# A change to a kernel

A Trainium2 kernel in raw Bass. Each change is traced through the code before it is run; then its result is given, and at the end why.

## The inputs

From the reference program:

~~~python
kernel_name = 'mk_xattn_ffn_d2_seqx_r2_41bdc3'
~~~

The reference program's inputs, by name, type and shape:

~~~text
x: float32 [8, 512, 512]
ctx_1024: float32 [8, 512, 512]
L0_xattn_Wq: float32 [512, 512]
L0_xattn_bq: float32 [512]
L0_xattn_Wk: float32 [512, 512]
L0_xattn_bk: float32 [512]
L0_xattn_Wv: float32 [512, 512]
L0_xattn_bv: float32 [512]
L0_xattn_Wo: float32 [512, 512]
L0_xattn_bo: float32 [512]
L0_ffn_Wc: float32 [512, 32, 4]
L0_ffn_bc: float32 [32, 4]
L0_ffn_W1: float32 [32, 4, 512, 32]
L0_ffn_b1: float32 [32, 4, 32]
L0_ffn_W2: float32 [32, 4, 512, 32]
L0_ffn_b2: float32 [32, 4, 512]
L1_xattn_igate_kernel: float32 [1536, 8]
L1_xattn_igate_bias: float32 [8]
L1_xattn_fgate_kernel: float32 [1536, 8]
L1_xattn_fgate_bias: float32 [8]
L1_ffn_W1: float32 [2048, 512]
L1_ffn_b1: float32 [2048]
L1_ffn_W2: float32 [512, 2048]
L1_ffn_b2: float32 [512]
~~~

## The kernel

This version passes the check below. Parts that the changes do not touch are left out, as marked.

~~~python
import numpy as np
import concourse.bass as bass
from concourse import mybir
from contextlib import ExitStack
F32 = mybir.dt.float32
BF16 = mybir.dt.bfloat16
F32R = mybir.dt.float32r
I32 = mybir.dt.int32
I16 = mybir.dt.int16
ALU = mybir.AluOpType
ACT = mybir.ActivationFunctionType
AX = mybir.AxisListType
P = 128
B, S, D = 8, 512, 512
T = S // P
C = D // P
LN_EPS = 1e-5
H0, DH0 = 16, 32
EXP, SETS, F = 32, 4, 32
# ... lines 20 to 48 left out
class Banks:
    def __init__(self, ctx, sems, nc, name, n, jobs, before=0):
        self.n = n
        self.before = [len(range(k, before, n)) for k in range(n)]
        self.per = [len(range(k, jobs, n)) for k in range(n)]
        self.t = [ctx.enter_context(nc.psum_tensor(f"{name}{k}", [P, 512], F32)) for k in range(n)]
        self.full = [sems.make(f"{name}_full{k}") for k in range(n)]
        self.free = [sems.make(f"{name}_free{k}") for k in range(n)]
    def bank(self, j):
        return self.t[j % self.n]
    def base(self, b, j):
        return 0 if b is None else b * self.per[j % self.n] + self.before[j % self.n]
    def wait_free(self, eng, b, j):
        eng.wait_ge(self.free[j % self.n], self.base(b, j) + (j // self.n + 1))
    def wait_full(self, eng, b, j):
        eng.wait_ge(self.full[j % self.n], self.base(b, j) + (j // self.n + 1))
    def wait_read(self, eng, b, j):
        eng.wait_ge(self.free[j % self.n], self.base(b, j) + (j // self.n + 2))
    def give_ahead(self, eng):
        for k in range(self.n):
            eng.sem_inc(self.free[k], 1)
class Chain:
    def __init__(self, eng, sem, b, per, before=0):
        self.eng, self.sem, self.b, self.per, self.before, self.n = eng, sem, b, per, before, 0
    def step(self, ins, apart=False):
        self.n += 1
        ins.then_inc(self.sem, 1)
        self.eng.wait_ge(self.sem, self.b * self.per + (self.before + self.n))
        if apart:
            self.n += 1
            self.eng.sem_inc(self.sem, 1)
    def close(self):
        assert self.n == self.per, (self.n, self.per)
def make_identity(nc, pool, sem, ident):
    nc.gpsimd.memset(ident[:, :], 0.0).then_inc(sem, 1)
# ... lines 84 to 86 left out
class Ring(Banks):
    def wait_free(self, eng, base, j):
        eng.wait_ge(self.free[j % self.n], base + (j // self.n + 1))
    def wait_full(self, eng, base, j):
        eng.wait_ge(self.full[j % self.n], base + (j // self.n + 1))
    def wait_read(self, eng, base, j):
        eng.wait_ge(self.free[j % self.n], base + (j // self.n + 2))
ROOT_STEPS = 12
def inverse_root(nc, step, dst, src, eps, value, square, parts=range(4)):
# ... lines 96 to 103 left out
class Norm:
    def __init__(self, ctx, sems, nc, name):
        self.nc = nc
        sb = lambda n, shape: ctx.enter_context(nc.sbuf_tensor(f"{name}_{n}", shape, F32))
        self.stats, self.mv, self.rstd = sb("stats", [P, T, 6]), sb("mv", [P, T, 2]), sb("rstd", [P, T])
        self.value, self.square = sb("value", [P, T]), sb("square", [P, T])
    def tile_stats(self, src, t):
        return self.nc.vector.bn_stats(self.stats[:, t, :], src[:, t, :])
    def moments(self, dve, chain, last):
        chain.step(last, apart=True)
        for t in range(T):
            last = self.nc.vector.bn_aggr(self.mv[:, t, :], self.stats[:, t, :])
        chain.step(last, apart=True)
    def scale(self, chain, parts=range(4)):
        inverse_root(self.nc, chain.step, self.rstd[:, :], self.mv[:, :, 1], LN_EPS, self.value[:, :], self.square[:, :], parts)
    def tile_result(self, src, dst, t):
        return self.nc.vector.tensor_scalar(dst[:, t, :], src[:, t, :], self.mv[:, t, 0:1], self.rstd[:, t:t + 1],
                                            ALU.subtract, ALU.mult)
    def on_vector(self, dve, chain, src, dst):
        for t in range(T):
            last = self.tile_stats(src, t)
        self.moments(dve, chain, last)
        self.scale(chain)
        for t in range(T):
            last = self.tile_result(src, dst, t)
        return last
def attention_phase(nc, sems, A, scratch, pool_stack_in):
    ctx = ExitStack()
    sb = lambda name, shape, dt=F32: ctx.enter_context(nc.sbuf_tensor("a_" + name, shape, dt))
    sem = lambda name: sems.make("a_" + name)
    tiled = lambda d: d.rearrange("b (t p) d -> b p t d", p=P)
    UNITS = H0 * T
    ALL = B * UNITS
    HM = P // DH0
    GROUPS = H0 // HM
    SCALE = DH0 ** -0.5
# ... lines 140 to 145 stand in the diff
    tile_of = lambda U: U % UG // HM
    head_of = lambda U: U % UNITS // UG * HM + U % HM
    PRODUCTS = ((0, 1, "Q", 1, 0), (4, 1, "K", 2, 0), (8, 1, "Q", 2, 0), (12, 1, "O", 0, -1), (16, 1, "O", 1, -1),
# ... lines 149 to 160 stand in the diff
    STEPS = ALL + PERM_AT + 2
    jobs = {k: n for n, k in enumerate(FIRST_PRODUCTS)}
    entries = {k: n for n, k in enumerate(FIRST_TURNS)}
    product_at = {g: [] for g in range(STEPS)}
    product_ended = {g: [] for g in range(-1, STEPS)}
    turn_at = {g: [] for g in range(STEPS)}
    for g in range(STEPS):
        if 1 <= g <= ALL:
            entries["P", g - 1] = len(entries)
        b, u = divmod(g, UNITS)
        for first, per, kind, n, off in PRODUCTS:
# ... lines 172 to 177 left out
        for at, kind, n, off in TURNS:
# ... lines 179 to 182 left out
    with ctx:
        w = {k: sb(k, [P, C, D]) for k in ("Wq", "Wk", "Wv", "Wo")}
        wc = sb("wc", [P, C, ES])
        biases = sb("biases", [P, 3, C])
        bq, bk, bv = (biases[:, k, :] for k in range(3))
        bo = sb("bo", [P, D])
        bc = sb("bc", [P, 1])
        tie, tie_i = sb("tie", [P, TG]), sb("tie_i", [P, TG])
# ... lines 191 to 203 stand in the diff
        rsumT = sb("rsumT", [P, S])
        attnT = sb("attnT", [P, 2, C, S])
        logit = sb("logit", [P, GB, TG])
        gmax = sb("gmax", [P, GB])
# ... lines 208 to 211 left out
        wscale, rscale = sb("wscale", [P, 2]), sb("rscale", [P, 2])
        norm0, norm1 = Norm(ctx, sems, nc, "a_norm0"), Norm(ctx, sems, nc, "a_norm1")
        work = Ring(ctx, sems, nc, "a_work", 2, 2)
        score = Ring(ctx, sems, nc, "a_score", 3, 3)
        turn = Ring(ctx, sems, nc, "a_turn", 2, 2)
        mix = Ring(ctx, sems, nc, "a_mix", 1, 1)
        loaded = sem("loaded")
        w_in = {k: sem(k + "_in") for k in w}
        x_in, x1_in, xs_read = sem("x_in"), sem("x1_in"), sem("xs_read")
        c_in = [sem(f"c_in{k}") for k in range(2)]
# ... lines 222 to 228 stand in the diff
        wide_ready = sem("wide_ready")
        x1_ready, x1_stored = sem("x1_ready"), sem("x1_stored")
        xn1_ready, xn1_stored = sem("xn1_ready"), sem("xn1_stored")
        permT_ready, permT_stored = sem("permT_ready"), sem("permT_stored")
        perm_stored = sem("perm_stored")
        dve_chain, pool_const = sem("dve_chain"), sem("pool_const")
        tie_ready, wq_ready, bo_ready, bo_full = (sem(n) for n in ("tie_ready", "wq_ready", "bo_ready", "bo_full"))
        bias_in, w_first = sem("bias_in"), {k: sem(k + "_first") for k in ("Wq", "Wk")}
        sp_parted, pe_parted, act_parted = sem("sp_parted"), sem("pe_parted"), sem("act_parted")
# ... lines 238 to 241 left out
        def stack_parts(eng, kind, M):
            b, m = divmod(M, GROUPS)
            if M >= 2:
                score.wait_full(eng, 0, (M - 1) * UG - 1)
            work.wait_read(eng, 0, jobs[kind, b, m])
            for i, part in enumerate({"K": KEY_PARTS, "Q": QUERY_PARTS}[kind]):
                for g in range(HM):
                    eng.dma_start(stack[kind][i * DH0:(i + 1) * DH0, M % 2, g, :].bitcast(F32),
                                  parts[kind][g * DH0:(g + 1) * DH0, part, :].bitcast(F32)).then_inc(stack_in[kind][M % 2], 16)
# ... lines 251 to 257 stand in the diff
                sp.dma_start(cT[:, 0], A["ctx_T"][0]).then_inc(c_in[0], 16)
                sp.dma_start(w["Wk"][:, :, 0:P], A["L0_xattn_Wk"].rearrange("(c p) n -> p c n", p=P)[:, :, 0:P]).then_inc(w_first["Wk"], 16)
                sp.dma_start(w["Wv"][:, :, :], A["L0_xattn_Wv"].rearrange("(c p) n -> p c n", p=P)).then_inc(w_in["Wv"], 16)
                sp.dma_start(w["Wk"][:, :, P:D], A["L0_xattn_Wk"].rearrange("(c p) n -> p c n", p=P)[:, :, P:D]).then_inc(w_in["Wk"], 16)
                sp.dma_start(w["Wo"][:, :, :], A["L0_xattn_Wo"].rearrange("(c p) n -> p c n", p=P)).then_inc(w_in["Wo"], 16)
                sp.dma_start(cT[:, 1], A["ctx_T"][1]).then_inc(c_in[1], 16)
                stack_parts(sp, "K", 0)
                stack_parts(sp, "K", 1)
                for b in range(B):
# ... lines 267 to 270 left out
                    if b > 0:
                        sp.wait_ge(x1_ready, b)
                        sp.dma_start(tiled(scratch["x1"])[b - 1], x1[:, :, :]).then_inc(x1_stored, 16)
                        sp.wait_ge(xn1_ready, b)
                        sp.dma_start(tiled(scratch["xn1"])[b - 1], xn1[:, :, :]).then_inc(xn1_stored, 16)
                    if b + 1 < B:
                        stack_parts(sp, "K", (b + 1) * GROUPS)
                    if b > 0:
                        sp.wait_ge(permT_ready, b)
                        sp.dma_start(scratch["permT"][b - 1], logit[:, :, :].rearrange("p g t -> p (g t)")).then_inc(permT_stored, 16)
                sp.wait_ge(x1_ready, B)
                sp.dma_start(tiled(scratch["x1"])[B - 1], x1[:, :, :]).then_inc(x1_stored, 16)
                sp.wait_ge(xn1_ready, B)
                sp.dma_start(tiled(scratch["xn1"])[B - 1], xn1[:, :, :]).then_inc(xn1_stored, 16)
                sp.wait_ge(permT_ready, B)
                sp.dma_start(scratch["permT"][B - 1], logit[:, :, :].rearrange("p g t -> p (g t)")).then_inc(permT_stored, 16)
                for stored in (x1_stored, xn1_stored, permT_stored, perm_stored):
                    sp.wait_ge(stored, 16 * B)
# ... lines 289 to 291 left out
            def _(pool):
                for ring in (work, score, turn, mix):
                    ring.give_ahead(pool)
                make_identity(nc, pool, pool_const, ident)
                nc.gpsimd.iota(tie_i[:, :], [[1, TG]], base=0, channel_multiplier=0,
                               allow_small_or_imprecise_dtypes=True).then_inc(tie_ready, 1)
                for tile, fill in ((one, 1.0), (up, ROUND), (down, -ROUND)):
                    nc.gpsimd.memset(tile[:, :], fill).then_inc(pool_const, 1)
                stack_parts(pool, "Q", 0)
# ... lines 301 to 306 stand in the diff
                        last = nc.gpsimd.tensor_tensor(x1[:, t, :], x1[:, t, :], bo[:, :], ALU.add)
                    last.then_inc(res_ready, 1)
                    if b + 1 < B:
                        stack_parts(pool, "Q", (b + 1) * GROUPS)
            @block.scalar
            def _(act):
                act.dma_start(xs[:, :, :], tiled(A["x"])[0]).then_inc(x_in, 16)
# ... lines 314 to 319 stand in the diff
                def turned(kind, b, n):
# ... lines 321 to 326 stand in the diff
                        dst = rsumT[:, :]
                    elif kind == "PM":
# ... lines 329 to 338 stand in the diff
                        return
                    j = jobs[kind, b, n]
                    work.wait_full(act, 0, j)
                    src = work.bank(j)[:, :]
                    if kind == "V":
                        nc.scalar.copy(v[:, b % 2, n, :], src).then_inc(work.free[j % 2], 1)
                    else:
                        if b or n:
                            wait_stack(act, kind, b * GROUPS + n - 1)
                        nc.scalar.activation(parts[kind][:, 0, :], src, ACT.Identity,
                                             bias={"K": bk, "Q": bq}[kind][:, n:n + 1]).then_inc(hi_ready, 1)
                def exponentials(U):
                    act.wait_ge(max_ready, U + 1)
                    if U >= 4:
                        turn.wait_full(act, 0, entries["P", U - 4])
# ... lines 354 to 359 stand in the diff
                    elif w > PIECES:
                        act.wait_ge(w_rounded, 4 * (w - PIECES))
                    act.dma_start(weights[:, :, :].rearrange("p k n -> p (k n)"), A["ffn_W"][w % PIECES]).then_inc(weights_in, 16)
# ... lines 363 to 367 left out
                def scale_weights(w, k):
# ... lines 369 to 372 left out
                    nc.scalar.activation(weights[:, k, :], weights[:, k, :], ACT.Identity, bias=up[:, :],
                                         scale=rscale[:, h:h + 1]).then_inc(w_scaled, 1)
# ... lines 375 to 380 left out
                def store_weights(w, k):
                    n = w - PIECES
                    act.wait_ge(w_rounded, 4 * n + k + 1)
                    act.dma_start(scratch["W"][n, :, k * 512:(k + 1) * 512], rounded[:, :]).then_inc(w_stored, 16)
                act.wait_ge(pool_const, 5)
                act.wait_ge(bias_in, 16)
                nc.scalar.mul(bq[:, :], bq[:, :], SCALE).then_inc(wq_ready, 1)
                act.wait_ge(w_first["Wq"], 16)
                nc.scalar.mul(w["Wq"][:, :, 0:P], w["Wq"][:, :, 0:P], SCALE).then_inc(wq_ready, 1)
                act.wait_ge(wq_ready, 2)
# ... lines 391 to 403 stand in the diff
                for g in range(STEPS):
                    b, u = divmod(g, UNITS)
                    if g < ALL:
                        exponentials(g)
                    if 1 <= g <= ALL and g % 2 == 1:
                        probs_out(nc.scalar.copy, act, g - 1)
# ... lines 410 to 413 left out
                    for job in product_ended[g - 1]:
                        product_out(*job)
                    piece, r = divmod(g, PIECE_UNITS)
                    k, rest = divmod(r - PIECE_AT, PIECE_STEP)
                    if piece < 2 * PIECES and 0 <= k < 4:
                        if rest == 0:
                            (sum_weights if piece < PIECES else scale_weights)(piece, k)
                        if rest == 2 and piece >= PIECES:
# ... lines 422 to 427 stand in the diff
                        if piece + 1 < 2 * PIECES:
                            load_weights(piece + 1)
                    if u == 26 and b + 2 < B:
                        act.wait_ge(xs_read, b + 2)
                        act.dma_start(xs[:, :, :], tiled(A["x"])[b + 2]).then_inc(x_in, 16)
                        work.wait_full(act, 0, jobs["K", b, GROUPS - 1])
                        act.dma_start(cT[:, b % 2], A["ctx_T"][b + 2]).then_inc(c_in[b % 2], 16)
                    if u == 44 and b < B:
# ... lines 436 to 438 left out
                        act.sem_inc(act_parted, 1)
                        act.dma_start(x1[:, :, :], tiled(A["x"])[b]).then_inc(x1_in, 16)
                    if u == PERM_AT and b >= 1:
                        turn.wait_read(act, 0, entries["PM", b - 1, 0])
                        act.dma_start(scratch["perm"].rearrange("(b t) p e -> b p t e", t=T)[b - 1], perm[:, :, :]).then_inc(perm_stored, 16)
            @block.vector
            def _(dve):
                dve.wait_ge(tie_ready, 1)
                nc.vector.tensor_scalar(tie[:, :], tie_i[:, :], 1e-6 / (TG - 1), None, ALU.mult).then_inc(tie_ready, 1)
                dve.wait_ge(tie_ready, 2)
                chain = Chain(dve, dve_chain, 0, 0)
                def low(kind, b, n):
                    j = jobs[kind, b, n]
# ... lines 452 to 457 stand in the diff
                                            negate=True).then_inc(max_ready, 1)
                def widen(M):
                    heads = slice(M % GROUPS * HM, M % GROUPS * HM + HM)
                    score.wait_read(dve, 0, M * UG + UG - 1)
                    chain.step(nc.vector.reciprocal(rsum[:, :, :], sums[:, heads, :]))
                    if M > 0:
                        turn.wait_full(dve, 0, entries["R", (M - 1) // GROUPS, (M - 1) % GROUPS])
                    nc.vector.tensor_copy(rwide[:, :, :, :], rsum[:, :, :].rearrange("p h t -> p t h").unsqueeze(3)
                                          .to_broadcast([P, T, HM, DH0])).then_inc(wide_ready, 1)
                def scale_mixed(M):
                    b, m = divmod(M, GROUPS)
                    turn.wait_read(dve, 0, entries["R", b, m])
                    mix.wait_full(dve, 0, M)
                    nc.vector.tensor_tensor(attnT[:, b % 2, m, :], mix.bank(M)[:, :], rsumT[:, :], ALU.mult).then_inc(mix.free[0], 1)
                def add_residual(b, t):
                    j = jobs["O", b, t]
                    if t == 0:
                        dve.wait_ge(res_ready, b + 1)
                    work.wait_full(dve, 0, j)
                    nc.vector.tensor_tensor(x1[:, t, :], work.bank(j)[:, :], x1[:, t, :], ALU.add).then_inc(work.free[j % 2], 1)
                    work.wait_read(dve, 0, j)
                    return norm1.tile_stats(x1, t)
                def choose(b):
# ... lines 481 to 484 left out
                    nc.vector.scalar_tensor_tensor(
                        logit[:, :, :], work.bank(j)[:, :].rearrange("p (g t) -> p g t", g=GB), bc[:, 0:1],
                        tie[:, :].unsqueeze(1).to_broadcast([P, GB, TG]), ALU.add, ALU.add).then_inc(work.free[j % 2], 1)
# ... lines 488 to 495 left out
                def weight_scales():
                    j = entries["SUM", SUM_BATCH, 0]
                    turn.wait_full(dve, 0, j)
                    nc.vector.tensor_scalar(wscale[:, :], turn.bank(j)[:, 0:2], 1.0 / (HID * D), 1e-5, ALU.mult, ALU.max).then_inc(turn.free[j % 2], 1)
                    turn.wait_read(dve, 0, j)
                    dve.sem_inc(rscale_ready, 1)
                    nc.vector.reciprocal(rscale[:, :], wscale[:, :]).then_inc(rscale_ready, 1)
                def clip_weights(w, k):
# ... lines 504 to 512 stand in the diff
                for g in range(STEPS):
                    b, u = divmod(g, UNITS)
                    if g + 1 < ALL:
                        maximum(g + 1)
                    if 1 <= g <= ALL and g % 2 == 0:
                        probs_out(nc.vector.tensor_copy, dve, g - 1)
                    if g > 0:
                        for job in product_ended[g - 2]:
                            if job[0] in ("K", "Q"):
# ... lines 522 to 529 left out
                    for job in product_ended[g - 1]:
                        if job[0] == "O":
                            last = add_residual(*job[1:])
                            if job[2] == T - 1:
                                norm1.moments(dve, chain, last)
                                dve.sem_inc(x1_ready, 1)
                    if b + 1 < B:
                        if u == STATS_AT:
                            dve.wait_ge(x_in, (b + 1) * 16 + 16)
                        if STATS_AT <= u < STATS_AT + T:
# ... lines 540 to 553 stand in the diff
                        if u == 39:
                            if b >= 2:
                                dve.wait_ge(xn1_stored, (b - 1) * 16)
                        if u in (40, 41):
                            for t in (2 * (u - 40), 2 * (u - 40) + 1):
                                last = norm1.tile_result(x1, xn1, t)
                        if u == 41:
                            chain.step(last)
# ... lines 562 to 565 left out
                    k, rest = divmod(r - PIECE_AT, PIECE_STEP)
# ... lines 567 to 573 left out
            def _(pe):
                pe.wait_ge(pool_const, 5)
                def scores(U):
                    M, t, g = group_of(U), tile_of(U), U % HM
                    if U % UG == 0:
                        wait_stack(pe, "K", M)
                        pe.sem_inc(pe_parted, 1)
                        wait_stack(pe, "Q", M)
                    score.wait_free(pe, 0, U)
                    nc.tensor.matmul(score.bank(U)[:, :], stack["Q"][:, M % 2, g, t * P:(t + 1) * P], stack["K"][:, M % 2, g, :],
                                     start=True, stop=True).then_inc(score.full[U % 3], 1)
                def turn_probs(U):
                    j = entries["P", U]
                    score.wait_read(pe, 0, U)
                    turn.wait_free(pe, 0, j)
                    for k in range(T):
                        last = nc.tensor.transpose(turn.bank(j)[:, k * P:(k + 1) * P], prob[:, U % 4, k * P:(k + 1) * P], ident[:, :])
                    last.then_inc(turn.full[j % 2], 1)
                def mix_values(q):
                    M, t = q // T, q % T
                    b = M // GROUPS
                    if t == 0:
                        mix.wait_free(pe, 0, M)
                        if M == 0:
                            pe.wait_ge(bo_ready, 1)
                            pe.sem_inc(pe_parted, 1)
                        if M % GROUPS == 0:
                            work.wait_read(pe, 0, jobs["V", b, T - 1])
                        pe.sem_inc(pe_parted, 1)
                    for U in (q * HM + HM - 2, q * HM + HM - 1):
                        turn.wait_read(pe, 0, entries["P", U])
                    cols = slice(t * P, (t + 1) * P)
                    for k in range(T):
# ... lines 607 to 613 stand in the diff
                    j = entries[kind, b, n]
                    cols = slice(n * P, (n + 1) * P)
                    if kind == "SUM":
                        turn.wait_free(pe, 0, j)
                        pe.wait_ge(w_total, 1)
# ... lines 619 to 633 stand in the diff
                    for t in range(T):
                        last = nc.tensor.transpose(turn.bank(j)[:, t * P:(t + 1) * P], src_of(t), ident[:, :])
                    last.then_inc(turn.full[j % 2], 1)
                def product(kind, b, n, steps):
# ... lines 638 to 647 stand in the diff
                            pe.sem_inc(pe_parted, 1)
                        if kind == "O" and n == 0:
                            mix.wait_read(pe, 0, b * GROUPS + GROUPS - 1)
                        work.wait_free(pe, 0, j)
                    lhsT_of, rhs_of = {"K": (lambda c: w["Wk"][:, c, cols], lambda c: cT[:, b % 2, c, :]),
                                       "Q": (lambda c: w["Wq"][:, c, cols], lambda c: xT[:, c, :]),
                                       "V": (lambda c: cT[:, b % 2, c, cols], lambda c: w["Wv"][:, c, :]),
                                       "O": (lambda c: attnT[:, b % 2, c, cols], lambda c: w["Wo"][:, c, :]),
                                       "L": (lambda c: wc[:, c, :], lambda c: attnT[:, b % 2, c, :])}[kind]
                    for c in steps:
                        last = nc.tensor.matmul(work.bank(j)[:, :], lhsT_of(c), rhs_of(c), start=c == 0, stop=c == C - 1)
                    if C - 1 in steps:
                        last.then_inc(work.full[j % 2], 1)
                pe.wait_ge(w_first["Wk"], 16)
                product("K", 0, 0, range(C))
# ... lines 663 to 676 stand in the diff
                for g in range(STEPS):
                    if g + AHEAD < ALL:
                        scores(g + AHEAD)
# ... lines 680 to 686 stand in the diff
                    for job in turn_at[g]:
                        turn_tiles(*job)
                    if g == 1:
                        pe.wait_ge(w_in["Wo"], 16)
                        pe.wait_ge(loaded, 16 * N_LOADS)
                        pe.wait_ge(bias_in, 16)
                        pe.sem_inc(pe_parted, 1)
# ... lines 694 to 697 left out
def experts_phase(nc, sems, A, scratch):
    ctx = ExitStack()
    sb = lambda name, shape, dt=F32: ctx.enter_context(nc.sbuf_tensor("b_" + name, shape, dt))
    sem = lambda name: sems.make("b_" + name)
# ... lines 702 to 704 left out
    CW = CH * P
    NE = 4
    GROUPS = EXP // NE
# ... lines 708 to 713 left out
    with ctx:
# ... lines 715 to 717 left out
        xn = sb("xn", [P, 2, T, CW])
# ... lines 719 to 726 left out
        work = Ring(ctx, sems, nc, "b_work", 6, 6)
# ... lines 728 to 737 left out
        sp_parted, pe_parted, act_parted = (sem(n) for n in ("sp_parted", "pe_parted", "act_parted"))
        with nc.Block() as block:
            @block.sync
            def _(sp):
                res_d = scratch["res"].rearrange("g (e s) d -> e g s d", s=SETS)
                perm_d = scratch["perm"].rearrange("(b t) p e -> b p t e", t=T)
                def load_rows(h, b):
# ... lines 745 to 749 left out
                    sp.dma_start(xn[:, m % 2], tiled(scratch["xn1"])[b, :, :, h * CW:(h + 1) * CW]).then_inc(xn_in[m % 2], 16)
# ... lines 751 to 939 left out
def tail_phase(nc, sems, A, scratch, out):
    ctx = ExitStack()
    sb = lambda name, shape, dt=F32: ctx.enter_context(nc.sbuf_tensor("c_" + name, shape, dt))
    sem = lambda name: sems.make("c_" + name)
# ... lines 944 to 949 left out
    FG = 32
# ... lines 951 to 1051 left out
    def items(order):
        first, period, rest = order
        for kind, n, m in first:
# ... lines 1055 to 1059 left out
        for kind, n, off in rest:
            yield kind, B + off, n
    job, count = {}, {"work": 0, "mix": 0, "ff": 0}
    for kind, m, n in items(PE_ORDER):
# ... lines 1064 to 1066 left out
    with ctx:
        ident, identb = sb("ident", [P, P]), sb("identb", [P, P], BF16)
# ... lines 1069 to 1075 left out
        wscale = sb("wscale", [P, 2])
# ... lines 1077 to 1080 left out
        xn = sb("xn", [P, T, D])
        xT, cT = sb("xT", [P, C, S]), sb("cT", [P, C, S])
# ... lines 1083 to 1098 left out
        mv, rstd = [sb(f"mv{k}", [P, T, 2]) for k in range(2)], [sb(f"rstd{k}", [P, T]) for k in range(2)]
# ... lines 1100 to 1108 left out
        work = Ring(ctx, sems, nc, "c_work", 3, 3)
# ... lines 1110 to 1118 left out
        xn_ready, xT_ready = sem("xn_ready"), sem("xT_ready")
# ... lines 1120 to 1135 left out
        dve_chain, act_chain, pool_chain = sem("dve_chain"), sem("act_chain"), sem("pool_chain")
        identb_ready, gkv_ready = sem("identb_ready"), sem("gkv_ready")
        pe_parted, pool_parted, sp_parted, dve_parted, act_parted = (
            sem(n) for n in ("pe_parted", "pool_parted", "sp_parted", "dve_parted", "act_parted"))
# ... lines 1140 to 1142 left out
        cols = lambda t: slice(t * P, (t + 1) * P)
# ... lines 1144 to 1146 left out
        def wait_full(eng, kind, m, n, k=0):
            ring = {"work": work, "mix": mix, "ff": ff}[BANKS_OF[kind][0]]
            ring.wait_full(eng, 0, job[kind, m, n] + k)
        def wait_read(eng, kind, m, n, k=0):
            ring = {"work": work, "mix": mix, "ff": ff}[BANKS_OF[kind][0]]
            ring.wait_read(eng, 0, job[kind, m, n] + k)
        with nc.Block() as block:
# ... lines 1154 to 1240 left out
            def _(pool):
# ... lines 1242 to 1247 left out
                chain = Chain(pool, pool_chain, 0, 0)
# ... lines 1249 to 1312 left out
            def _(act):
# ... lines 1314 to 1322 left out
                chain = Chain(act, act_chain, 0, 0)
# ... lines 1324 to 1348 left out
                def normalize(k, m):
# ... lines 1350 to 1356 left out
                    for t in range(T):
                        nc.scalar.activation(xn[:, t, :], x[:, m % NX, t, :], ACT.Identity, bias=nmr[k][:, t:t + 1],
                                             scale=rstd[k][:, t:t + 1]).then_inc((xn_ready, xh_ready)[k], 1)
                def round_tokens(m):
                    act.wait_ge(xr_ready, m + 1)
                    for t in range(T):
                        nc.scalar.activation(xn[:, t, :], xn[:, t, :], ACT.Identity, bias=rndo[:, :],
                                             scale=xr[:, t:t + 1]).then_inc(xround_ready, 1)
# ... lines 1365 to 1377 left out
                def logs(m):
                    if m > 0:
                        wait_full(act, "ROWS", m - 1, 0)
                    row = gate_rows[:, 0, :]
# ... lines 1382 to 1405 left out
                def round_hidden(f, t):
                    act.wait_ge(hscale_ready, f * T + t + 1)
                    nc.scalar.activation(hidden(f, t), hidden(f, t), ACT.Identity, bias=rndo[:, :],
                                         scale=hr[:, t:t + 1]).then_inc(hround_ready, 1)
# ... lines 1410 to 1449 left out
            def _(dve):
# ... lines 1451 to 1455 left out
                chain = Chain(dve, dve_chain, 0, 0)
# ... lines 1457 to 1461 left out
                def tile_stats(k, m, t):
                    return nc.vector.bn_stats(stats[k][:, t, :], x[:, m % NX, t, :])
                def moments(k, m):
                    if m > 0:
                        dve.wait_ge((xn_ready, xh_ready)[k], m * T)
                    for t in range(T):
                        last = nc.vector.bn_aggr(mv[k][:, t, :], stats[k][:, t, :])
                    step(last)
                    seed(k, m, mv[k][:, :, 1], LN_EPS, value[k][:, :], rstd[k][:, :])
# ... lines 1471 to 1481 left out
                def rows(m):
                    row = lambda k: gate_rows[:, k, :]
# ... lines 1484 to 1509 left out
                def columns(m):
# ... lines 1511 to 1517 left out
                    turned = work.bank(j)[:, 0:3 * P].rearrange("p (a t h) -> p a t h", a=3, h=FG)
# ... lines 1519 to 1651 left out
            def _(pe):
# ... lines 1653 to 1663 left out
                def scatter(m, t):
# ... lines 1665 to 1677 left out
                    for part in (b2h, b2l):
                        last = nc.tensor.matmul(bank[:, :], permT[:, t * P:(t + 1) * P], part[:, :], start=False, stop=part is b2l,
                                                skip_group_check=True)
# ... lines 1681 to 1685 left out
                def gates(m):
# ... lines 1687 to 1691 left out
                    for part, src in ((gkv, cT), (gk, xT)):
                        if src is xT:
                            pe.wait_ge(xT_ready, (m + 1) * C)
                        for c in range(C):
                            for k in range(2):
                                for t in range(T):
                                    last = nc.tensor.matmul(bank[t * FG:(t + 1) * FG, k * P:(k + 1) * P], part[:, c, k, :], src[:, c, cols(t)],
                                                            start=src is cT and c == 0 and k == 0, stop=src is xT and c == C - 1,
                                                            skip_group_check=True)
# ... lines 1701 to 1730 left out
                def pair_mix(m, p):
                    j = job["MIX", m, p]
                    for k in range(2):
                        wait_read(pe, "SCO", m, p, k)
                        mix.wait_free(pe, 0, j + k)
                        pe.sem_inc(pe_parted, 1)
# ... lines 1737 to 1741 left out
                    for i in range(1, T):
                        for k in range(2):
                            last = nc.tensor.matmul(mix.bank(j + k)[:, i * DV:(i + 1) * DV], xg[half(k), p % 2, cols(i - 1)],
                                                    state[half(k), p % 2, i - 1, :], start=False, stop=True, skip_group_check=True)
                            if i == T - 1:
                                last.then_inc(mix.full[(j + k) % 2], 1)
# ... lines 1748 to 1752 left out
                def up(f, t):
                    if t == 0:
# ... lines 1755 to 1758 left out
                        pe.sem_inc(pe_parted, 1)
                    for k in range(UP_JOBS):
# ... lines 1761 to 1765 left out
                        last.then_inc(ff.full[j % 3], 1)
# ... lines 1767 to 1770 left out
                def down(f, t):
                    for k in range(HT_JOBS):
                        wait_read(pe, "HT", f, t, k)
                    pe.sem_inc(pe_parted, 1)
# ... lines 1775 to 1778 left out
                    last.then_inc(ff.full[j % 3], 1)
# ... lines 1780 to 1799 left out
                        turn_hidden(m, n)
                    else:
                        down(m, n)
def build(nc, A, out):
# ... lines 1804 to 1810 stand in the diff
            attention_phase(nc, sems, A, scratch, pool_stack_in)
        with Semaphores(nc) as sems:
            experts_phase(nc, sems, A, scratch)
        with Semaphores(nc) as sems:
            tail_phase(nc, sems, A, scratch, out)
INPUTS = ["x", "ctx_1024", "L0_xattn_Wq", "L0_xattn_Wk", "L0_xattn_Wv", "L0_xattn_Wo", "L0_xattn_bo", "L0_ffn_Wc", "L0_ffn_bc", "L0_ffn_b2",
          "L1_ffn_b1", "L1_ffn_b2"]
def laid_out(inputs):
    ctx, w1, b1, w2 = (inputs[k] for k in ("ctx_1024", "L0_ffn_W1", "L0_ffn_b1", "L0_ffn_W2"))
    up, down = inputs["L1_ffn_W1"], inputs["L1_ffn_W2"]
    NE, PASSES = 4, 2
    kernels, biases = np.zeros((P, 3 * C, 2, 32), np.float32), np.zeros((T, 32, 2), np.float32)
    for k, gate in enumerate(("i", "f")):
        kernels[:, :, k, 0:H1] = inputs[f"L1_xattn_{gate}gate_kernel"].reshape(3 * C, P, H1).transpose(1, 0, 2)
        biases[:, 0:H1, k] = inputs[f"L1_xattn_{gate}gate_bias"]
    return {
# ... lines 1827 to 1832 stand in the diff
        "experts_W2": w2.transpose(0, 1, 3, 2).reshape(EXP, SETS * F, D),
        "experts_b1": b1.reshape(EXP, SETS * F).transpose(1, 0),
        "ffn_W": np.concatenate((up.transpose(1, 0).reshape(C, P, HID),
                         down.transpose(1, 0).reshape(C, HC // C, P, D).transpose(0, 2, 1, 3).reshape(C, P, HID))),
    }
def kernel(**inputs):
# ... lines 1839 to 1841 left out
    arrays, A = {}, {}
    inputs = {k: np.asarray(a) for k, a in inputs.items()}
    for name, a in list((k, inputs[k]) for k in INPUTS) + list(laid_out(inputs).items()):
        a = np.ascontiguousarray(a)
        arrays["in_" + name] = a
        A[name] = nc.dram_tensor("in_" + name, a.shape, mybir.dt.from_np(a.dtype), kind="ExternalInput").ap()
# ... lines 1848 to 1851 left out
~~~

## The check

Each version is built for the chip and then run in the instruction-level simulator with its race detector on. The run must end, and the outputs must be finite and agree with the reference within bounds. A version can fail by a data race, a semaphore race, a deadlock, NaN or inf, wrong values, a read of memory that it has not written, or a refusal by the build. The simulator fills memory that was never written with NaN and refuses most reads of bytes that still belong to an earlier tile.

## Change 1, to the kernel above

~~~diff
--- before.py
+++ after.py
@@ -140,6 +140,7 @@
     UG = HM * T
     AHEAD = 2
     MIX_AT = HM + 2
+    SLOTS = 2 * HM + 2
     QUERY_PARTS, KEY_PARTS = (0, 0, 1, 1), (0, 1, 0, 1)
     batch_of = lambda U: U // UNITS
     group_of = lambda U: U // UG
@@ -149,12 +150,11 @@
                 (20, 1, "K", 3, 0), (24, 1, "Q", 3, 0), (28, 1, "O", 2, -1), (32, 1, "O", 3, -1), (36, 1, "V", 0, 1),
                 (40, 1, "K", 0, 1), (44, 1, "Q", 0, 1), (48, 2, "L", 0, -1), (50, 1, "V", 1, 1), (54, 1, "V", 2, 1),
                 (58, 1, "V", 3, 1), (62, 2, "K", 1, 1))
-    TURNS = ((1, "R", 3, -1), (17, "R", 0, 0), (33, "R", 1, 0), (35, "XT", 0, 1), (37, "XT", 1, 1), (39, "XT", 2, 1), (41, "XT", 3, 1),
-             (43, "NT", 0, -1), (45, "NT", 1, -1), (46, "NT", 2, -1), (47, "NT", 3, -1), (49, "R", 2, 0), (54, "PM", 0, -1),
+    TURNS = ((1, "R", 3, -1), (17, "R", 0, 0), (23, "NM", 0, 1), (33, "R", 1, 0), (43, "NT", 0, -1), (45, "NT", 1, -1), (46, "NT", 2, -1), (47, "NT", 3, -1), (49, "R", 2, 0), (54, "PM", 0, -1),
              (58, "SUM", 0, 0))
-    FIRST_TURNS = [("XT", 0, c) for c in range(C)]
-    FIRST_PRODUCTS = [("K", 0, 0), ("V", 0, 0), ("V", 0, 1), ("Q", 0, 0), ("V", 0, 2), ("V", 0, 3), ("K", 0, 1)]
-    STATS_AT, SCALE_AT, RESULT_AT = 13, 17, 21
+    FIRST_TURNS = [("NM", 0, 0)]
+    FIRST_PRODUCTS = [("K", 0, 0)] + [("V", 0, t) for t in range(T)] + [("K", 0, 1), ("Q", 0, 0)]
+    STATS_AT, SCALE_AT, COLUMNS_AT, ROWS_AT = 13, 17, 21, 26
     CHOICE_AT, PERM_AT = 51, 57
     PIECE_UNITS, PIECE_AT, PIECE_STEP = ALL // (2 * PIECES), 8, 4
     PIECE_OUT, SUM_BATCH = 24, B // 2 - 1
@@ -191,13 +191,14 @@
         ident = sb("ident", [P, P])
         xs = sb("xs", [P, T, D])
         x1 = sb("x1", [P, T, D])
-        xn, xn1 = sb("xn", [P, T, D]), sb("xn1", [P, T, D])
+        xn1 = sb("xn1", [P, T, D])
+        norm_cols, norm_turned, norm_rows = sb("norm_cols", [P, 2, T]), sb("norm_turned", [2 * T, P]), sb("norm_rows", [P, 2, S])
         xT, cT = sb("xT", [P, C, S]), sb("cT", [P, 2, C, S])
         parts = {"Q": sb("q_parts", [P, 2, S], F32R), "K": sb("k_parts", [P, 2, S], F32R)}
         stack = {"Q": sb("q_stack", [P, 2, HM, S], F32R), "K": sb("k_stack", [P, 2, HM, S], F32R)}
         v = sb("v", [P, 2, T, H0 * DH0])
         prob = sb("prob", [P, 4, S])
-        probT = sb("probT", [P, 2, HM, T, P])
+        probT = sb("probT", [P, SLOTS, T, P])
         negmax = sb("negmax", [P, UNITS])
         sums, rsum = sb("sums", [P, H0, T]), sb("rsum", [P, HM, T])
         rwide = sb("rwide", [P, T, HM, DH0])
@@ -222,7 +223,10 @@
         weights_in, w_summed, w_total, rscale_ready = sem("weights_in"), sem("w_summed"), sem("w_total"), sem("rscale_ready")
         w_scaled, w_clipped, w_rounded = sem("w_scaled"), sem("w_clipped"), sem("w_rounded")
         w_stored, wscale_stored = sem("w_stored"), sem("wscale_stored")
-        res_ready, xn_ready = sem("res_ready"), sem("xn_ready")
+        res_ready, norm_ready = sem("res_ready"), sem("norm_ready")
+        norm_turned_ready, norm_stored, norm_in, xT_in, xT_ready = (
+            sem(n) for n in ("norm_turned_ready", "norm_stored", "norm_in", "xT_in", "xT_ready"))
+        pool_chain = sem("pool_chain")
         hi_ready = sem("hi_ready")
         stack_in = {"Q": pool_stack_in, "K": [sem(f"K_stack_in{k}") for k in range(2)]}
         max_ready = sem("max_ready")
@@ -251,7 +255,7 @@
         with nc.Block() as block:
             def probs_out(copy, eng, U):
                 turn.wait_full(eng, 0, entries["P", U])
-                copy(probT[:, U // HM % 2, U % HM, :, :],
+                copy(probT[:, U % SLOTS, :, :],
                      turn.bank(entries["P", U])[:, :].rearrange("p (k q) -> p k q", k=T)).then_inc(turn.free[entries["P", U] % 2], 1)
             @block.sync
             def _(sp):
@@ -301,6 +305,13 @@
                 for b in range(B):
                     for m in (1, 2, 3):
                         stack_parts(pool, "Q", b * GROUPS + m)
+                    if b + 1 < B:
+                        pool.wait_ge(xT_in, (b + 2) * 16)
+                        pool.wait_ge(norm_in, (b + 2) * 16)
+                        row = lambda k: norm_rows[:, k, :].unsqueeze(1).to_broadcast([P, C, S])
+                        nc.gpsimd.tensor_tensor(xT[:, :, :], xT[:, :, :], row(0), ALU.subtract).then_inc(pool_chain, 1)
+                        pool.wait_ge(pool_chain, b + 1)
+                        nc.gpsimd.tensor_tensor(xT[:, :, :], xT[:, :, :], row(1), ALU.mult).then_inc(xT_ready, 1)
                     pool.wait_ge(bo_ready, 1)
                     pool.wait_ge(x1_in, b * 16 + 16)
                     for t in range(T):
@@ -314,6 +325,7 @@
                 act.dma_start(w["Wq"][:, :, 0:P], A["L0_xattn_Wq"].rearrange("(c p) n -> p c n", p=P)[:, :, 0:P]).then_inc(w_first["Wq"], 16)
                 act.dma_start(biases[:, :, :].rearrange("p k c -> p (k c)"), A["biases"]).then_inc(bias_in, 16)
                 act.dma_start(w["Wq"][:, :, P:D], A["L0_xattn_Wq"].rearrange("(c p) n -> p c n", p=P)[:, :, P:D]).then_inc(w_in["Wq"], 16)
+                act.dma_start(xT[:, :, :], A["x_T"][0]).then_inc(xT_in, 16)
                 act.dma_start(bo[:, :], A["L0_xattn_bo"].partition_broadcast(P)).then_inc(loaded, 16)
                 act.dma_start(bc[:, :], A["L0_ffn_bc"].rearrange("e (s o) -> (e s) o", o=1)).then_inc(loaded, 16)
                 act.dma_start(wc[:, :, :], A["L0_ffn_Wc"].rearrange("(c p) e s -> p c (e s)", p=P)).then_inc(loaded, 16)
@@ -321,6 +333,13 @@
                     j = entries[kind, b, n]
                     turn.wait_full(act, 0, j)
                     src = turn.bank(j)[:, :]
+                    if kind == "NM":
+                        if b:
+                            act.wait_ge(norm_stored, b * 16)
+                        nc.scalar.copy(norm_turned[:, :], turn.bank(j)[0:2 * T, 0:P]).then_inc(turn.free[j % 2], 1)
+                        turn.wait_read(act, 0, j)
+                        act.dma_start(scratch["norm"][b], norm_turned[:, :]).then_inc(norm_stored, 16)
+                        return
                     if kind == "R":
                         if b or n:
                             mix.wait_read(act, 0, b * GROUPS + n - 1)
@@ -329,10 +348,8 @@
                         if b:
                             act.wait_ge(perm_stored, b * 16)
                         dst = perm[:, :, :].rearrange("p a b -> p (a b)")
-                    elif kind == "NT":
+                    else:
                         dst = attnT[:, b % 2, n, :]
-                    else:
-                        dst = xT[:, n, :]
                     nc.scalar.copy(dst, src).then_inc(turn.free[j % 2], 1)
                 def product_out(kind, b, n):
                     if kind in ("O", "L"):
@@ -354,6 +371,13 @@
                     u = U % UNITS
                     nc.scalar.activation(prob[:, U % 4, :], score.bank(U)[:, :], ACT.Exp, bias=negmax[:, u:u + 1],
                                          accum_out=sums[:, head_of(U), tile_of(U):tile_of(U) + 1]).then_inc(score.free[U % 3], 1)
+                def load_norm(b):
+                    act.wait_ge(norm_stored, (b + 1) * 16)
+                    if b:
+                        act.wait_ge(xT_ready, b)
+                    act.sem_inc(act_parted, 1)
+                    act.dma_start(norm_rows[:, :, :].rearrange("p k s -> p (k s)"),
+                                  scratch["norm"][b].rearrange("k p -> (k p)").partition_broadcast(P)).then_inc(norm_in, 16)
                 def load_weights(w):
                     if PIECES >= w > 0:
                         act.wait_ge(w_summed, 4 * w)
@@ -391,13 +415,13 @@
                 product_out("K", 0, 0)
                 for t in range(T // 2):
                     product_out("V", 0, t)
-                for c in range(C):
-                    turned("XT", 0, c)
-                product_out("Q", 0, 0)
+                turned("NM", 0, 0)
+                load_norm(0)
+                for t in range(T // 2, T):
+                    product_out("V", 0, t)
                 act.wait_ge(w_in["Wq"], 16)
                 nc.scalar.mul(w["Wq"][:, :, P:D], w["Wq"][:, :, P:D], SCALE).then_inc(wq_ready, 1)
-                for t in range(T // 2, T):
-                    product_out("V", 0, t)
+                product_out("Q", 0, 0)
                 act.wait_ge(xs_read, 1)
                 act.dma_start(xs[:, :, :], tiled(A["x"])[1]).then_inc(x_in, 16)
                 load_weights(0)
@@ -422,6 +446,11 @@
                             round_weights(piece, k)
                         if rest == 3 and piece >= PIECES:
                             store_weights(piece, k)
+                    if u == ROWS_AT and b + 1 < B:
+                        load_norm(b + 1)
+                    if u == C * 7 and b + 1 < B:
+                        work.wait_full(act, 0, jobs["Q", b, GROUPS - 1])
+                        act.dma_start(xT[:, :, :], A["x_T"][b + 1]).then_inc(xT_in, 16)
                     if r == PIECE_OUT and piece < 2 * PIECES:
                         if piece == PIECES:
                             act.dma_start(scratch["wscale"], wscale[:, :]).then_inc(wscale_stored, 16)
@@ -452,6 +481,12 @@
                     dve.wait_ge(hi_ready, b * (2 * GROUPS) + (2 * n + (kind == "Q") + 1))
                     nc.vector.scalar_tensor_tensor(parts[kind][:, 1, :], work.bank(j)[:, :], {"K": bk, "Q": bq}[kind][:, n:n + 1],
                                                    parts[kind][:, 0, :].bitcast(F32), ALU.add, ALU.subtract).then_inc(work.free[j % 2], 1)
+                def norm_columns(b):
+                    if b:
+                        turn.wait_full(dve, 0, entries["NM", b - 1, 0])
+                    nc.vector.tensor_copy(norm_cols[:, 0, :], norm0.mv[:, :, 0])
+                    chain.step(nc.vector.tensor_copy(norm_cols[:, 1, :], norm0.rstd[:, :]))
+                    dve.sem_inc(norm_ready, 1)
                 def maximum(U):
                     score.wait_full(dve, 0, U)
                     nc.vector.tensor_reduce(negmax[:, U % UNITS:U % UNITS + 1], score.bank(U)[:, :], AX.X, ALU.max,
@@ -504,9 +539,17 @@
                     dve.wait_ge(w_scaled, 4 * (w - PIECES) + k + 1)
                     nc.vector.tensor_scalar(weights[:, k, :], weights[:, k, :], ROUND - 1.0, ROUND + 1.0, ALU.max, ALU.min).then_inc(w_clipped, 1)
                 dve.wait_ge(x_in, 16)
-                norm0.on_vector(dve, chain, xs, xn).then_inc(xn_ready, 1)
-                dve.wait_ge(xn_ready, 1)
+                for t in range(T):
+                    last = norm0.tile_stats(xs, t)
+                norm0.moments(dve, chain, last)
                 dve.sem_inc(xs_read, 1)
+                norm0.scale(chain)
+                norm_columns(0)
+                dve.wait_ge(xT_in, 16)
+                dve.wait_ge(norm_in, 16)
+                row = lambda k: norm_rows[:, k, :].unsqueeze(1).to_broadcast([P, C, S])
+                chain.step(nc.vector.tensor_tensor(xT[:, :, :], xT[:, :, :], row(0), ALU.subtract))
+                nc.vector.tensor_tensor(xT[:, :, :], xT[:, :, :], row(1), ALU.mult).then_inc(xT_ready, 1)
                 low("K", 0, 0)
                 low("Q", 0, 0)
                 maximum(0)
@@ -540,14 +583,11 @@
                             last = norm0.tile_stats(xs, u - STATS_AT)
                         if u == STATS_AT + T - 1:
                             norm0.moments(dve, chain, last)
+                            dve.sem_inc(xs_read, 1)
                         if SCALE_AT <= u < SCALE_AT + 4:
                             norm0.scale(chain, (u - SCALE_AT,))
-                        if RESULT_AT <= u < RESULT_AT + T:
-                            last = norm0.tile_result(xs, xn, u - RESULT_AT)
-                        if u == RESULT_AT + T - 1:
-                            chain.step(last)
-                            dve.sem_inc(xn_ready, 1)
-                            dve.sem_inc(xs_read, 1)
+                        if u == COLUMNS_AT:
+                            norm_columns(b + 1)
                     if b >= 1:
                         if u in (37, 38):
                             norm1.scale(chain, (2 * (u - 37), 2 * (u - 37) + 1))
@@ -607,7 +647,7 @@
                         for g in range(HM):
                             h = M % GROUPS * HM + g
                             last = nc.tensor.matmul(mix.bank(M)[g * DH0:(g + 1) * DH0, cols], v[:, b % 2, k, h * DH0:(h + 1) * DH0],
-                                                    probT[:, q % 2, g, k, :], start=k == 0, stop=k == T - 1, skip_group_check=True)
+                                                    probT[:, (q * HM + g) % SLOTS, k, :], start=k == 0, stop=k == T - 1, skip_group_check=True)
                     if t == T - 1:
                         last.then_inc(mix.full[0], 1)
                 def turn_tiles(kind, b, n):
@@ -619,15 +659,19 @@
                         nc.tensor.matmul(turn.bank(j)[:, 0:2], one[:, :].to_broadcast([P, P]), w_sum[:, :],
                                          start=True, stop=True).then_inc(turn.full[j % 2], 1)
                         return
-                    if kind == "XT" and n == 0:
-                        pe.wait_ge(xn_ready, b + 1)
-                    elif kind == "NT" and n == 0:
+                    if kind == "NM":
+                        turn.wait_free(pe, 0, j)
+                        pe.wait_ge(norm_ready, b + 1)
+                        nc.tensor.transpose(turn.bank(j)[0:2 * T, 0:P], norm_cols[:, :, :].rearrange("p k t -> p (k t)"),
+                                            ident[:, :]).then_inc(turn.full[j % 2], 1)
+                        return
+                    if kind == "NT" and n == 0:
                         pe.wait_ge(xn1_ready, b + 1)
                     elif kind == "R":
                         pe.wait_ge(wide_ready, b * GROUPS + n + 1)
                     elif kind == "PM":
                         pe.wait_ge(permT_ready, b + 1)
-                    src_of = {"XT": lambda t: xn[:, t, cols], "NT": lambda t: xn1[:, t, cols],
+                    src_of = {"NT": lambda t: xn1[:, t, cols],
                               "R": lambda t: rwide[:, t, :, :].rearrange("p h d -> p (h d)"),
                               "PM": lambda t: logit[:, t * 4:(t + 1) * 4, :].rearrange("p g t -> p (g t)")}[kind]
                     turn.wait_free(pe, 0, j)
@@ -638,10 +682,13 @@
                     j = jobs[kind, b, n]
                     cols = slice(n * P, (n + 1) * P)
                     if 0 in steps:
-                        turned = {("Q", 0): "XT", ("L", 0): "NT"}.get((kind, n))
+                        turned = {("L", 0): "NT"}.get((kind, n))
                         if turned:
                             for c in (C - 2, C - 1):
                                 turn.wait_read(pe, 0, entries[turned, b, c])
+                            pe.sem_inc(pe_parted, 1)
+                        if kind == "Q" and n == 0:
+                            pe.wait_ge(xT_ready, b + 1)
                             pe.sem_inc(pe_parted, 1)
                         if kind in ("K", "V") and n == 0:
                             pe.wait_ge(c_in[b % 2], (b // 2 + 1) * 16)
@@ -663,14 +710,13 @@
                 pe.wait_ge(w_in["Wv"], 16)
                 for t in range(T // 2):
                     product("V", 0, t, range(C))
-                for c in range(C):
-                    turn_tiles("XT", 0, c)
-                pe.wait_ge(wq_ready, 2)
-                product("Q", 0, 0, range(C))
+                turn_tiles("NM", 0, 0)
                 for t in range(T // 2, T):
                     product("V", 0, t, range(C))
                 pe.wait_ge(w_in["Wk"], 16)
                 product("K", 0, 1, range(C))
+                pe.wait_ge(wq_ready, 2)
+                product("Q", 0, 0, range(C))
                 for U in range(AHEAD):
                     scores(U)
                 pe.wait_ge(wq_ready, 3)
@@ -680,7 +726,8 @@
                     if 1 <= g <= ALL:
                         turn_probs(g - 1)
                     q, rest = divmod(g - MIX_AT, HM)
-                    if rest == 0 and 0 <= q < ALL // HM:
+                    if rest == 0 and q % 2 == 1 and 0 <= q < ALL // HM:
+                        mix_values(q - 1)
                         mix_values(q)
                     for kind, b, n, steps in product_at[g]:
                         product(kind, b, n, steps)
@@ -1804,7 +1851,7 @@
     scratch = {k: nc.dram_tensor("scratch_" + k, shape, BF16 if k == "W" else F32).ap() for k, shape in (
         ("x1", (B, S, D)), ("xn1", (B, S, D)), ("permT", (B, ES, S)), ("perm", (B * T, P, ES)),
         ("res", (G, ES, D)), ("m", (B, H1, S)), ("g", (B, H1, (T - 1) * P)), ("W", (PIECES, P, HID)),
-        ("wscale", (P, 2)))}
+        ("wscale", (P, 2)), ("norm", (B, 2 * T, P)))}
     with Semaphores(nc) as pool_sems:
         pool_stack_in = [pool_sems.make(f"a_Q_stack_in{k}") for k in range(2)]
         with Semaphores(nc) as sems:
@@ -1827,6 +1874,7 @@
         "biases": np.stack([inputs["L0_xattn_b" + k].reshape(C, P) for k in ("q", "k", "v")]).transpose(2, 0, 1).reshape(P, 3 * C),
         "gate_kernels": kernels.reshape(P, 3 * C * 2 * 32),
         "gate_biases": biases.reshape(T * 32, 2),
+        "x_T": inputs["x"].reshape(B, S, C, P).transpose(0, 3, 2, 1),
         "ctx_T": ctx.reshape(B, S, C, P).transpose(0, 3, 2, 1),
         "experts_W1": w1.reshape(EXP // NE, NE, SETS, PASSES, C // PASSES, P, F).transpose(3, 0, 5, 1, 2, 4, 6).reshape(
             PASSES, EXP // NE, P, NE * SETS * (C // PASSES) * F),
~~~

### Trace

1. Hunks in order.
- Constants: adds `SLOTS = 2 * HM + 2` (10).
- Schedules: "XT" turns leave `TURNS` and "NM" enters at 23. `FIRST_TURNS` shrinks to NM. `FIRST_PRODUCTS` becomes K0, V0..V3, K1, Q0. `RESULT_AT` goes; `COLUMNS_AT` and `ROWS_AT` come.
- Tiles: `xn` goes; `norm_cols`, `norm_turned`, `norm_rows` come; `probT` has 10 slots.
- Semaphores: `xn_ready` goes; `norm_ready`, `norm_turned_ready`, `norm_stored`, `norm_in`, `xT_in`, `xT_ready`, `pool_chain` come.
- `probs_out` writes slot `U % SLOTS`.
- Pool: normalises `xT` in place for batch b+1.
- Act: loads `x_T[0]`; NM branch in `turned`; `load_norm`; prologue reordered; steps 26 and 28 load rows and `xT`.
- Vector: `norm_columns`; the prologue normalises batch 0's `xT`; the loop drops `tile_result`.
- PE: mix reads `(q * HM + g) % SLOTS`; NM transpose; Q0 waits `xT_ready`; prologue reordered; mixes run in pairs.
- Build: `scratch["norm"]` and input `x_T`.

2. Numbers: HM = 4, T = 4, UG = 16, UNITS = 64, ALL = 512, MIX_AT = 6. Do ten probT slots suffice? With q odd, units 4q-4..4q+3 are mixed at g = 4q+6. By then PE has turned unit 4q+5, so ten units (4q-4..4q+5) are live. Unit 4q+6 reuses the slot of 4q-4; its transpose is issued at g = 4q+7, after the mix on PE, and `probs_out` waits that transpose's `turn.full`. The Trainium skill states that matmuls start and complete in program order, so the overwrite follows the reads. First trip: q = 1, g = 10, units 0..7. Last: q = 127, g = 514 < 571. At g = 2, q = -1 is stopped by `0 <= q`.

3. Does the mix wait for every copy? It waits entries P,4q+2 and P,4q+3. NM at u = 23 falls between P,22 and P,23, so these two share a bank. The other bank's preceding entry, P,21, is covered because NM's own `turn.wait_free(pe, 0, j)` requires that bank's previous entry to have been read. Closed by that line.

4. Shapes of the norm path. `norm_cols` [128, 2, 4] turned gives [8, 128], row k*4+t. The store to `scratch["norm"][b]` and the flat reading `k p -> (k p)` place token t*128+p of row k at k*512 + t*128 + p, which matches `norm_rows[:, k, s]` and the `(t p)` tiling. `x_T` is [B, P, C, S] with d = c*128+p, the layout that Wq's `(c p)` rows need. The arithmetic is still subtract the mean, multiply by rstd. GpSimd touches only SBUF here. Legal and correct in value.

5. DRAM round trip: `norm_turned` is copied, `turn.wait_read(act, 0, j)` waits for that copy, and then the store is issued. `load_norm` waits `norm_stored >= (b + 1) * 16` before reading. The next copy waits `norm_stored >= b * 16`. Ordered by completion counts.

6. Space: growth is 4096 (`probT`) + 4096 (`norm_rows`) + 512 + 32 - 8192 (`xn`) = 544 bytes. The declarations partly left out prevent an exact total. Visible tiles: w 32768, wc 2048, xs/x1/xn1 24576, xT and cT 24576, parts 8192, stack 32768, v 16384, prob 8192, probT 20480, attnT 16384, rwide/rsumT/logit/bo 8192, norm_rows 4096, together 198656, plus about 2.3 KB of small tiles. The hidden `perm`, `weights` and `rounded` would add about 11 KB if sized as their uses suggest, giving about 212.3 KB against about 208 KiB. This is tight, but no overrun is shown.

7. Prologue on PE, with ring numbers. `jobs`: K0 = 0, V0 = 1, V1 = 2, V2 = 3, V3 = 4, K1 = 5, Q0 = 6. `work` has two banks, so K0 and V1 both use bank 0. `give_ahead` sets each free semaphore to 1.
- K0: `wait_free` needs free[0] >= 1, met.
- V0: free[1] >= 1, met.
- V1: free[0] >= 2//2+1 = 2. One more increment of `work.free[0]` is required, and it must come from K0's reader.
- `turn_tiles("NM", 0, 0)` follows V1 in PE's program order.

8. Who frees K0's bank? On Act, `product_out("K", 0, 0)` runs the Identity activation, whose increment is `hi_ready`, not `work.free`. The increment sits in `low`: `nc.vector.scalar_tensor_tensor(parts[kind][:, 1, :], work.bank(j)...).then_inc(work.free[j % 2], 1)`. So Vector must reach `low("K", 0, 0)`.

9. Vector's prologue order: `dve.wait_ge(x_in, 16)`, stats, moments, scale, `norm_columns(0)`, then `dve.wait_ge(xT_in, 16)`, `dve.wait_ge(norm_in, 16)`, two `xT` operations, and only then `low("K", 0, 0)`. What raises `norm_in` to 16? Only the DMA in `load_norm(0)` on Act.

10. Act's prologue order: `product_out("K", 0, 0)`, `product_out("V", 0, t)` for t = 0, 1, `turned("NM", 0, 0)`, `load_norm(0)`. The V1 call waits `work.full[0] >= 2`, which needs PE's V1. `turned` waits the NM transpose, which PE issues after V1. Even without Act's V1 call, the NM wait leads back to the same place.

11. Is there an escape? The cycle reads: PE V1 waits `work.free[0] >= 2`; that needs Vector `low("K", 0, 0)`; Vector waits `norm_in >= 16`; that needs Act `load_norm(0)`; Act waits PE's V1 and NM; NM is behind V1 on PE. Another increment of `work.free[0]` could only come from a reader of a later bank-0 job, which PE has not issued. In the removed code Vector waited on `x_in` before the norm and reached `low("K", 0, 0)` without PE, so XT behind V1 was harmless. The new `norm_in` wait closes the loop. The hunk prints Vector's lines contiguously from `x_in` to `maximum(0)`, so no `low` hides among them.

12. Could the wait in `product` be skipped for these jobs? `work.wait_free(pe, 0, j)` stands under `if 0 in steps`, and the prologue passes `range(C)`, which contains 0. It is executed.

13. Remaining places, briefly. Loop batches: Pool waits `xT_in` and `norm_in` for (b+2)*16, and Act reloads `xT` at u = 28 after `work.wait_full` on Q,b,3 (product at u = 24), so Q3's matmuls have finished reading. `load_norm(b+1)` at u = 26 waits `xT_ready >= b+1`, so the previous rows are consumed. `norm_columns(b+1)` at u = 21 waits the previous NM's `turn.full`. None of these fails, and none is reached.

14. Weighing: the cycle of steps 7 to 12 lies in the first products, holds on every schedule, and uses only printed lines. The tight space total of step 6 is a lesser possibility that would make the build refuse. The expected result is that PE stands at V1, Vector at `norm_in` and Act at V1's full semaphore, for ever: a deadlock.

Verdict before the run: it deadlocks (chance of passing: 3 in 100).

### Result

The version deadlocked.

~~~text
DeadlockException: Deadlock detected!
simulate(): machine quiescent with 35 timeline(s) still parked — deadlock:
  core 0 I-1383: parked on SemWait { wait: SyncWait { sync_type: semaphore, id: 102, ant_name: Some("a_work_full0"), wait_mode: sem_ge_imm, wait_value: Some(2), wait_reg: None }, receive_overhead_ns: 8 }
  core 0 I-4344: parked on SemWait { wait: SyncWait { sync_type: semaphore, id: 141, ant_name: Some("a_norm_in"), wait_mode: sem_ge_imm, wait_value: Some(16), wait_reg: None }, receive_overhead_ns: 7 }
[cut]
~~~

## Trying a fix

Steps 7 to 11 found this cycle. The line on `a_work_full0` >= 2 is Act at V1; the line on `a_norm_in` >= 16 is Vector before `low("K", 0, 0)`. PE's own line lies in the cut part. K0's bank must be freed before that wait.

~~~diff
--- before.py
+++ after.py
@@ -546,4 +546,5 @@
                 norm0.scale(chain)
                 norm_columns(0)
+                low("K", 0, 0)
                 dve.wait_ge(xT_in, 16)
                 dve.wait_ge(norm_in, 16)
@@ -551,5 +552,4 @@
                 chain.step(nc.vector.tensor_tensor(xT[:, :, :], xT[:, :, :], row(0), ALU.subtract))
                 nc.vector.tensor_tensor(xT[:, :, :], xT[:, :, :], row(1), ALU.mult).then_inc(xT_ready, 1)
-                low("K", 0, 0)
                 low("Q", 0, 0)
                 maximum(0)
~~~

`low("K", 0, 0)` needs only K0's product and `hi_ready` >= 1, both available before V1. Its increment brings `work.free[0]` to 2, so PE can issue V1 and NM, and Act can reach `load_norm(0)`. Q0 still follows `xT_ready`. No count or tile changes. The loop's new `xT` and norm handshakes have not been run far; a race or a wait hidden there is the remaining risk. Chance of passing: 85 in 100.

The patched version passed the check.

The cycle is gone, and no later race, deadlock or wrong value showed. The patch cures the fault. It keeps every part of the change and moves only `low("K", 0, 0)`, so Vector's first `xT` normalisation now stands behind K0's `low`. `low("Q", 0, 0)` rightly stays after it, since Q0 needs `xT_ready`. The patched version was not run on a chip.

## Why change 1 failed

The rule that decides is that an engine may not wait for an event standing behind work that needs something which that engine does only after the wait; here that is the freeing of K0's bank. It follows from `wait_free` in `Ring`, `give_ahead` in `Banks` and program order. Before the change Vector's norm needed only `x_in` and its own `dve_chain` and `xn_ready`, not PE. A chip would hang too: the Trainium skill's hang page lists an unsatisfiable set of semaphore waits as a cause (not run).

The trace in hindsight. Steps 7 to 11 decided it; step 8 found that K0's bank is freed by `low` rather than by Act. Step 6 rested on guessed sizes for left-out tiles. The message itself shows that the build reached the simulator, so space did not stop it. The patched version keeps the same tiles and passed, which also bears out in the simulator the loop-batch checks of step 13 and the probT slots of steps 2 and 3.

To carry over. When a change adds a wait to an engine, list what that engine signals only after the wait, such as the PSUM banks it still has to free, and check whether the awaited event stands behind work that needs one of those signals.
